# Rescheduling of the projection and feed-forward phase: two-deep prefetch of input chunks, earlier normalisation, and separated PSUM reads and splits of Q and K

A Trainium2 kernel in raw Bass, reviewed for correctness before it was run.

## The reference

~~~python
import numpy as np
import jax
import jax.numpy as jnp
def _softmax(x, axis=-1):
    return jax.nn.softmax(x, axis=axis)
def _gelu(x):
    return jax.nn.gelu(x, approximate=True)
def _silu(x):
    return jax.nn.silu(x)
def _sigmoid(x):
    return jax.nn.sigmoid(x)
def _layernorm(x, axis=-1, eps=1e-05):
    m = jnp.mean(x, axis=axis, keepdims=True)
    v = jnp.var(x, axis=axis, keepdims=True)
    return (x - m) / jnp.sqrt(v + eps)
def _scatter_add(tgt, idx, src, axis=0):
    return tgt.at[idx].add(src)
def _segment_sum(src, seg, n):
    return jax.ops.segment_sum(src, seg, n)
kernel_name = 'mk_prb_d1_jaxref_r4_eceb4e'
def setup_inputs(seed: int=0):
    np.random.seed(seed)
    _w = jnp.asarray
    def _L0_attn_setup():
        import jax, jax.numpy as jnp
        import numpy as np
        import math
        B, T, C = (2, 512, 256)
        H, L = (16, 64)
        DH = C // H
        DHE = DH // 2
        THETA = 10000.0
        def _rope_cache(t, dim):
            inv_freq = 1.0 / THETA ** (jnp.arange(0, dim, 2, dtype=jnp.float32) / dim)
            freqs = jnp.arange(t, dtype=jnp.float32)[:, None] * inv_freq[None, :]
            emb = jnp.concatenate((freqs, freqs), axis=-1)
            return (jnp.cos(emb), jnp.sin(emb))
        def _apply_rope(x, cos, sin):
            x1 = x[..., 0::2]
            x2 = x[..., 1::2]
            rot = jnp.stack((-x2, x1), axis=-1).reshape(x.shape)
            return x * cos[None, None] + rot * sin[None, None]
        key = jax.random.key(seed)
        ks = jax.random.split(key, 10)
        s = 0.02
        return {'x': jax.random.normal(ks[0], (B, T, C), jnp.float32), 'Wq_down': jax.random.normal(ks[1], (C, H * L), jnp.float32) * s, 'Wk_down': jax.random.normal(ks[2], (C, H * L), jnp.float32) * s, 'Wv_down': jax.random.normal(ks[3], (C, H * L), jnp.float32) * s, 'Wq_up_c': jax.random.normal(ks[4], (L, DHE), jnp.float32) * s, 'Wq_up_e': jax.random.normal(ks[5], (L, DHE), jnp.float32) * s, 'Wk_up_c': jax.random.normal(ks[6], (L, DHE), jnp.float32) * s, 'Wk_up_e': jax.random.normal(ks[7], (L, DHE), jnp.float32) * s, 'Wv_up': jax.random.normal(ks[8], (L, DH), jnp.float32) * s, 'Wc': jax.random.normal(ks[9], (C, C), jnp.float32) * s}
    _L0_attn_in = _L0_attn_setup()
    def _L0_ffn_setup():
        import jax, jax.numpy as jnp
        import numpy as np
        EPS = 1e-06
        LN_EPS = 1e-05
        def _absmean_core(W):
            gamma = jnp.mean(jnp.abs(W)) + EPS
            Ws = W / gamma
            Wq = jnp.sign(Ws) * jnp.minimum(jnp.round(jnp.abs(Ws)), 1.0)
            return (Wq, gamma)
        @jax.custom_vjp
        def absmean(W):
            return _absmean_core(W)[0]
        def _absmean_fwd(W):
            Wq, gamma = _absmean_core(W)
            return (Wq, gamma)
        def _absmean_bwd(gamma, g):
            return (g / gamma,)
        absmean.defvjp(_absmean_fwd, _absmean_bwd)
        def layernorm(x, w, b, eps=LN_EPS):
            mu = jnp.mean(x, axis=-1, keepdims=True)
            var = jnp.mean((x - mu) ** 2, axis=-1, keepdims=True)
            return (x - mu) * jax.lax.rsqrt(var + eps) * w + b
        key = jax.random.key(seed)
        k1, k2, k3 = jax.random.split(key, 3)
        d, h = (256, 1024)
        B, T = (8, 512)
        return {'x': jax.random.normal(k1, (B, T, d), jnp.float32), 'W_fc': jax.random.normal(k2, (h, d), jnp.float32), 'ln_w': jnp.ones((h,), jnp.float32), 'ln_b': jnp.zeros((h,), jnp.float32), 'W_proj': jax.random.normal(k3, (d, h), jnp.float32)}
    _L0_ffn_in = _L0_ffn_setup()
    _d = {'L0_attn_x': _L0_attn_in['x'], 'L0_attn_Wq_down': _L0_attn_in['Wq_down'], 'L0_attn_Wk_down': _L0_attn_in['Wk_down'], 'L0_attn_Wv_down': _L0_attn_in['Wv_down'], 'L0_attn_Wq_up_c': _L0_attn_in['Wq_up_c'], 'L0_attn_Wq_up_e': _L0_attn_in['Wq_up_e'], 'L0_attn_Wk_up_c': _L0_attn_in['Wk_up_c'], 'L0_attn_Wk_up_e': _L0_attn_in['Wk_up_e'], 'L0_attn_Wv_up': _L0_attn_in['Wv_up'], 'L0_attn_Wc': _L0_attn_in['Wc'], 'L0_ffn_W_fc': _L0_ffn_in['W_fc'], 'L0_ffn_ln_w': _L0_ffn_in['ln_w'], 'L0_ffn_ln_b': _L0_ffn_in['ln_b'], 'L0_ffn_W_proj': _L0_ffn_in['W_proj']}
    _x0 = _d['L0_attn_x']
    _d['L0_attn_x'] = jax.random.normal(jax.random.fold_in(jax.random.key(seed), 1), (4, 2048, 256), dtype=_x0.dtype)
    del _x0
    return _d
def reference(L0_attn_x, L0_attn_Wq_down, L0_attn_Wk_down, L0_attn_Wv_down, L0_attn_Wq_up_c, L0_attn_Wq_up_e, L0_attn_Wk_up_c, L0_attn_Wk_up_e, L0_attn_Wv_up, L0_attn_Wc, L0_ffn_W_fc, L0_ffn_ln_w, L0_ffn_ln_b, L0_ffn_W_proj):
    def _L0_attn_ref(x, Wq_down, Wk_down, Wv_down, Wq_up_c, Wq_up_e, Wk_up_c, Wk_up_e, Wv_up, Wc):
        import jax, jax.numpy as jnp
        import numpy as np
        import math
        B, T, C = (2, 512, 256)
        H, L = (16, 64)
        DH = C // H
        DHE = DH // 2
        THETA = 10000.0
        def _rope_cache(t, dim):
            inv_freq = 1.0 / THETA ** (jnp.arange(0, dim, 2, dtype=jnp.float32) / dim)
            freqs = jnp.arange(t, dtype=jnp.float32)[:, None] * inv_freq[None, :]
            emb = jnp.concatenate((freqs, freqs), axis=-1)
            return (jnp.cos(emb), jnp.sin(emb))
        def _apply_rope(x, cos, sin):
            x1 = x[..., 0::2]
            x2 = x[..., 1::2]
            rot = jnp.stack((-x2, x1), axis=-1).reshape(x.shape)
            return x * cos[None, None] + rot * sin[None, None]
        b, t, c = x.shape
        q_lat = (x @ Wq_down).reshape(b, t, H, L)
        k_lat = (x @ Wk_down).reshape(b, t, H, L)
        v_lat = (x @ Wv_down).reshape(b, t, H, L)
        q_c = jnp.einsum('bthl,ld->bhtd', q_lat, Wq_up_c)
        q_e = jnp.einsum('bthl,ld->bhtd', q_lat, Wq_up_e)
        k_c = jnp.einsum('bthl,ld->bhtd', k_lat, Wk_up_c)
        k_e = jnp.einsum('bthl,ld->bhtd', k_lat, Wk_up_e)
        v = jnp.einsum('bthl,ld->bhtd', v_lat, Wv_up)
        cos, sin = _rope_cache(t, DHE)
        q = jnp.concatenate([q_c, _apply_rope(q_e, cos, sin)], axis=-1)
        k = jnp.concatenate([k_c, _apply_rope(k_e, cos, sin)], axis=-1)
        scale = 1.0 / math.sqrt(DH)
        scores = jnp.einsum('bhqd,bhkd->bhqk', q, k) * scale
        causal = jnp.tril(jnp.ones((t, t), dtype=bool))
        scores = jnp.where(causal[None, None], scores, -jnp.inf)
        att = jax.nn.softmax(scores, axis=-1)
        y = jnp.einsum('bhqk,bhkd->bhqd', att, v)
        y = y.transpose(0, 2, 1, 3).reshape(b, t, c)
        return y @ Wc
    def _L0_ffn_ref(x, W_fc, ln_w, ln_b, W_proj):
        import jax, jax.numpy as jnp
        import numpy as np
        EPS = 1e-06
        LN_EPS = 1e-05
        def _absmean_core(W):
            gamma = jnp.mean(jnp.abs(W)) + EPS
            Ws = W / gamma
            Wq = jnp.sign(Ws) * jnp.minimum(jnp.round(jnp.abs(Ws)), 1.0)
            return (Wq, gamma)
        @jax.custom_vjp
        def absmean(W):
            return _absmean_core(W)[0]
        def _absmean_fwd(W):
            Wq, gamma = _absmean_core(W)
            return (Wq, gamma)
        def _absmean_bwd(gamma, g):
            return (g / gamma,)
        absmean.defvjp(_absmean_fwd, _absmean_bwd)
        def layernorm(x, w, b, eps=LN_EPS):
            mu = jnp.mean(x, axis=-1, keepdims=True)
            var = jnp.mean((x - mu) ** 2, axis=-1, keepdims=True)
            return (x - mu) * jax.lax.rsqrt(var + eps) * w + b
        h = jnp.einsum('btd,hd->bth', x, absmean(W_fc))
        h = jax.nn.gelu(h, approximate=False)
        h = layernorm(h, ln_w, ln_b)
        return jnp.einsum('bth,dh->btd', h, absmean(W_proj))
    x = L0_attn_x
    xn = _layernorm(x, axis=-1)
    x = x + _L0_attn_ref(xn, L0_attn_Wq_down, L0_attn_Wk_down, L0_attn_Wv_down, L0_attn_Wq_up_c, L0_attn_Wq_up_e, L0_attn_Wk_up_c, L0_attn_Wk_up_e, L0_attn_Wv_up, L0_attn_Wc) + _L0_ffn_ref(xn, L0_ffn_W_fc, L0_ffn_ln_w, L0_ffn_ln_b, L0_ffn_W_proj)
    return x
_drawn_inputs = setup_inputs
def setup_inputs(seed=0):
    import zlib
    import numpy as np
    out = dict(_drawn_inputs(seed))
    spreads = {'L0_ffn_ln_w': (1.0, 0.2), 'L0_ffn_ln_b': (0.0, 0.1)}
    factors = {'L0_attn_Wq_down': 8.0,
     'L0_attn_Wk_down': 8.0,
     'L0_attn_Wv_down': 8.0,
     'L0_attn_Wq_up_c': 8.0,
     'L0_attn_Wq_up_e': 8.0,
     'L0_attn_Wk_up_c': 8.0,
     'L0_attn_Wk_up_e': 8.0,
     'L0_attn_Wv_up': 8.0,
     'L0_attn_Wc': 8.0}
    for name, (base, spread) in spreads.items():
        noise = np.random.default_rng([zlib.crc32(name.encode()), seed]).standard_normal(out[name].shape)
        drawn = base * np.exp(spread * noise) if base else spread * noise
        out[name] = jnp.asarray(drawn.astype(out[name].dtype))
    for name, factor in factors.items():
        out[name] = (out[name] * factor).astype(out[name].dtype)
    return out
~~~

## The kernel before

This version passed the check below.

Parts that the change does not touch are left out, as marked.

~~~python
import concourse.bass as bass
from concourse import mybir
from contextlib import ExitStack
fp32 = mybir.dt.float32
fp16 = mybir.dt.float16
bf16 = mybir.dt.bfloat16
ALU = mybir.AluOpType
ACT = mybir.ActivationFunctionType
AX = mybir.AxisListType
P = 128
B, T, C = 4, 2048, 256
H, L, DH = 16, 64, 16
HID = 1024
CC = C // P
HC = HID // P
CH = 512
NCH = B * T // CH
SUB = CH // P
TC = T // CH
G = 4
NQ = B * H // G
QB = H // G
PARTS = 3
LN_EPS = 1e-5
W_EPS = 1e-6
# ... lines 26 to 46 left out
def make_weights(nc, io, w):
    with ExitStack() as ctx:
        def sb(name, shape, dt=fp32):
            return ctx.enter_context(nc.sbuf_tensor(name, shape, dt))
        def sem(name):
            return ctx.enter_context(nc.semaphore(name))
# ... lines 53 to 73 left out
        tp = [ctx.enter_context(nc.psum_tensor(f"wp_t{i}", [P, CH], fp32)) for i in range(2)]
        fo = [ctx.enter_context(nc.psum_tensor(f"wp_f{i}", [P, CH], fp32)) for i in range(2)]
        th = [ctx.enter_context(nc.psum_tensor(f"wp_h{i}", [P, 1024], fp16)) for i in range(2)]
        sm = ctx.enter_context(nc.psum_tensor("wp_s", [P, CH], fp32))
# ... lines 78 to 117 left out
        def _(pool):
# ... lines 119 to 127 left out
            pool.wait_ge(s_wmax, 1)
            pool.partition_all_reduce(w["wall"][:, :], wmax[:, :], P, bass.bass_isa.ReduceOp.max).then_inc(s_wall, 1)
        @block.vector
        def _(dve):
# ... lines 132 to 134 left out
            dve.wait_ge(s_ff, 32)
            dve.tensor_reduce(out=asum[:, 0:1], in_=fc[:, :, :], axis=AX.XY, op=ALU.add,
                              apply_absolute_value=True).then_inc(s_asum, 1)
            dve.tensor_reduce(out=asum[:, 1:2], in_=pj[:, :, :], axis=AX.XY, op=ALU.add,
                              apply_absolute_value=True).then_inc(s_asum, 1)
            dve.wait_ge(s_up, 16 * 10)
# ... lines 141 to 150 left out
            dve.wait_ge(s_sum, 1)
            me.done(dve.tensor_scalar(thr[:, :], sm[:, 0:2], 0.5 / (HID * C), 0.5 * W_EPS, ALU.mult, ALU.add))
            me.wait()
            me.done(dve.tensor_scalar(nthr[:, :], thr[:, :], -1.0, None, ALU.mult))
            me.wait()
            for n, (raw, neg, ter) in enumerate(((fc, fneg, fter), (pj, pneg, pter))):
                flat = [t[:, :, :].rearrange("p a b -> p (a b)") for t in (raw, neg, ter)]
                me.done(dve.tensor_scalar(flat[1], flat[0], nthr[:, n:n + 1], None, ALU.is_lt))
                me.wait()
                dve.scalar_tensor_tensor(out=flat[2], in0=flat[0], scalar=thr[:, n:n + 1], in1=flat[1],
                                         op0=ALU.is_gt, op1=ALU.subtract).then_inc(s_ter, 1)
            dve.wait_ge(s_misc, 64)
            dve.tensor_reduce(out=wmax[:, :], in_=lnw[:, :], axis=AX.X, op=ALU.max, apply_absolute_value=True)\
                .then_inc(s_wmax, 1)
            dve.wait_ge(s_wall, 1)
            me.done(dve.tensor_scalar(w["wmax"][:, :], w["wall"][:, :], 1e-30, None, ALU.max))
            me.wait()
            me.done(dve.reciprocal(wrec[:, :], w["wmax"][:, :]))
            me.wait()
            me.done(dve.tensor_scalar(w["lnw"][:, :], lnw[:, :], wrec[:, 0:1], None, ALU.mult))
            me.wait()
            for n in range(2):
                dve.wait_ge(s_th, n + 1)
                dve.tensor_copy(w["WF"][:, n, :], th[n % 2][:, :]).then_inc(s_thr, 1)
            for n in range(2):
                dve.wait_ge(s_th, 3 + n)
                for k in range(4):
                    hc = 4 * n + k
                    src = th[n % 2][:, k * C:(k + 1) * C]
                    dve.tensor_copy(w["WP"][:, hc, :], src)
                    dve.tensor_scalar(ww[:, hc, :], src, w["lnw"][:, hc:hc + 1], None, ALU.mult)
                    i = dve.tensor_scalar(wb[:, hc, :], src, lnb[:, hc:hc + 1], None, ALU.mult)
                i.then_inc(s_thr, 1)
            dve.wait_ge(s_cs, 1)
            dve.tensor_scalar(w["NB"][:, :], sm[:, 0:C], -1.0, None, ALU.mult)
            dve.tensor_copy(w["CB"][:, :], sm[:, C:2 * C]).then_inc(s_cs, 1)
        @block.scalar
        def _(act):
            for m in range(3):
# ... lines 190 to 195 left out
                for cc in range(CC):
# ... lines 197 to 201 left out
                    base = m * 2 * P
                    src = fo[cc][:, 0:H * DH].rearrange("p (h e) -> p h e", e=DH)
                    act.activation(w["WQK"][:, cc, base:base + P].rearrange("p (h e) -> p h e", e=8),
                                   src[:, :, 0:8], ACT.Copy, scale=scale)
                    for g in range(2):
                        i = act.activation(
                            w["WQK"][:, cc, base + P + 64 * g:base + P + 64 * (g + 1)].rearrange("p (h d) -> p h d", d=4),
                            src[:, :, 8 + 4 * g:12 + 4 * g], ACT.Copy, scale=scale)
                    i.then_inc(s_for, 1)
        @block.tensor
# ... lines 212 to 253 left out
            i.then_inc(s_cs, 1)
def project_and_feed_forward(nc, io, w, scr):
    with ExitStack() as ctx:
        def sb(name, shape, dt=fp32):
            return ctx.enter_context(nc.sbuf_tensor(name, shape, dt))
        def sem(name):
            return ctx.enter_context(nc.semaphore(name))
        X = [sb(f"x{i}", [P, SUB, C]) for i in range(2)]
        xn = sb("xn", [P, SUB, C])
        xT = sb("xT", [P, CC, CH])
        xh = sb("xh", [P, CC, CH], fp16)
        xl = sb("xl", [P, CC, CH], fp16)
        st6 = sb("st6", [P, SUB, 6])
        mv = sb("mv", [P, SUB, 2])
        ve = sb("ve", [P, SUB])
        rstd = sb("rstd", [P, SUB])
        nmr = sb("nmr", [P, SUB])
        part = [sb(f"part{i}", [P, PARTS, CH], bf16) for i in range(4)]
        rope = sb("rope", [P, CH])
        rot = sb("rot", [P, CH])
        rest = sb("rest", [P, CH])
        Vs = sb("Vs", [P, SUB, C])
        g = sb("g", [P, HC, 2, CH])
        gh = sb("gh", [P, HC, CH], fp16)
        gl = sb("gl", [P, HC, CH], fp16)
        gsum = sb("gsum", [P, 2, CH])
        fst = sb("fst", [P, SUB, 2])
        fmm = sb("fmm", [P, SUB])
        fve = sb("fve", [P, SUB])
        frs = sb("frs", [P, SUB])
        frw = sb("frw", [P, SUB])
        ft = sb("ft", [P, SUB, C])
        xc = sb("xc", [P, SUB, C])
        R = sb("R", [P, SUB, C])
        bank = [ctx.enter_context(nc.psum_tensor(f"bank{i}", [P, CH], fp32)) for i in range(8)]
        x_loaded = [sem(f"x_loaded{i}") for i in range(2)]
        stats_ready = sem("stats_ready")
        rstd_ready = sem("rstd_ready")
        fvar_ready = sem("fvar_ready")
        frs_ready = sem("frs_ready")
        xn_ready = sem("xn_ready")
        xT_in_psum = sem("xT_in_psum")
        xT_ready = sem("xT_ready")
        xl_ready = sem("xl_ready")
        qk_ready = sem("qk_ready")
        high_ready = sem("high_ready")
        qk_read = sem("qk_read")
        part_ready = sem("part_ready")
        part_stored = sem("part_stored")
        v_ready = sem("v_ready")
# ... lines 304 to 307 left out
        gh_ready = sem("gh_ready")
        g2_ready = sem("g2_ready")
        gl_ready = sem("gl_ready")
        gsum_ready = sem("gsum_ready")
        xc_ready = sem("xc_ready")
        ffn_ready = sem("ffn_ready")
        ffn_read = sem("ffn_read")
        R_ready = sem("R_ready")
        R_stored = sem("R_stored")
        steps = sem("dve_steps")
        pool_steps = sem("pool_steps_p")
        hidden_bank = [bank[i] for i in (6, 7, 4, 5)]
        block = ctx.enter_context(nc.Block())
        x_v = io["x"].rearrange("(n s p) c -> n p s c", p=P, s=SUB)
        R_v = scr["R"].rearrange("(n s p) c -> n p s c", p=P, s=SUB)
        V_v = scr["V"].rearrange("n (t s p) c -> n t p s c", p=P, s=SUB)
        qk_v = [scr[m].rearrange("a b (h e) t -> a b h e t", e=DH) for m in ("Q", "K")]
        STORES = 2 * 3 * PARTS
        @block.sync
        def _(sp):
            grant(sp, (R_ready, 1), (R_stored, 16), (v_stored, 16), (part_stored, 16))
            sp.dma_start(X[0][:, :, :], x_v[0]).then_inc(x_loaded[0], 16)
            with sp.Fori(0, NCH // 2) as i2:
                for par in range(2):
                    ch = i2 * 2 + par
                    sp.wait_ge(R_ready, ch + 1)
                    nxt = (ch + 1) % NCH
                    sp.dma_start(X[1 - par][:, None, :, :], x_v[bass.ds(nxt, 1), :, :, :].rearrange("n p s c -> p n s c"))\
                        .then_inc(x_loaded[1 - par], 16)
                    b, t = ch // TC, ch % TC
                    def store_part(m, tile):
                        sp.wait_ge(part_ready, ch * 4 + 2 * m + tile + 1)
                        rows = [(0, P, 0, 8)] if tile == 0 else [(0, 64, 8, 4), (64, 64, 12, 4)]
                        for a in range(PARTS):
                            for p0, n, e0, ne in rows:
                                dst = qk_v[m][a, bass.ds(b, 1), :, e0:e0 + ne, bass.ds(t * CH, CH)]
                                sp.dma_start(dst, part[2 * m + tile][p0:p0 + n, a, :]).then_inc(part_stored, 16)
                    for m in range(2):
                        for tile in range(2):
                            store_part(m, tile)
                    sp.wait_ge(v_read, ch * 2 + 2)
                    for hq in range(QB):
                        sp.dma_start(V_v[bass.ds(b * QB + hq, 1), bass.ds(t, 1), :, :, :].rearrange("n t p s c -> p (n t) s c"),
                                     Vs[:, None, :, hq * G * DH:(hq + 1) * G * DH]).then_inc(v_stored, 16)
                    sp.wait_ge(R_ready, ch + 2)
                    sp.dma_start(R_v[bass.ds(ch, 1), :, :, :].rearrange("n p s c -> p n s c"), R[:, None, :, :])\
                        .then_inc(R_stored, 16)
            sp.wait_ge(x_loaded[0], 16 * (NCH // 2 + 1))
            sp.wait_ge(v_stored, 16 + 16 * QB * NCH)
            sp.wait_ge(part_stored, 16 + 16 * STORES * NCH)
            sp.wait_ge(R_stored, 16 + 16 * NCH)
        @block.gpsimd
        def _(pool):
            me = Steps(pool, pool_steps, HC - 2)
            def rsqrt(out, in_):
                return pool.tensor_tensor(out=out[:, :], in0=in_[:, :], in1=w["mhalf"][:, :], op=ALU.pow)
            pool.wait_ge(stats_ready, 1)
            rsqrt(rstd, ve).then_inc(rstd_ready, 1)
            with pool.Fori(0, NCH // 2) as i2:
                for par in range(2):
                    ch = i2 * 2 + par
                    me.start(ch)
                    pool.wait_ge(x_loaded[par], i2 * 16 + 16)
                    pool.wait_ge(R_ready, ch + 1)
                    pool.tensor_tensor(out=xc[:, :, :], in0=X[par][:, :, :],
                                       in1=w["CB"][:, None, :].to_broadcast([P, SUB, C]), op=ALU.add).then_inc(xc_ready, 1)
                    for hc in range(1, HC):
                        if hc == 4:
                            pool.wait_ge(stats_ready, ch + 2)
                            rsqrt(rstd, ve).then_inc(rstd_ready, 1)
                        pool.wait_ge(g2_ready, ch * HC + hc + 1)
                        if hc > 1:
                            me.wait()
                        i = pool.tensor_tensor(out=gsum[:, :, :], in0=g[:, 0, :, :] if hc == 1 else gsum[:, :, :],
                                               in1=g[:, hc, :, :], op=ALU.add)
                        if hc < HC - 1:
                            me.done(i)
                    i.then_inc(gsum_ready, 1)
                    pool.wait_ge(fvar_ready, ch + 1)
                    rsqrt(frs, fve).then_inc(frs_ready, 1)
                    me.end()
        @block.vector
        def _(dve):
            me = Steps(dve, steps, 19)
            spare = dve.alloc_register("spare_of_dve")
            def stats(x, loaded, count):
                dve.wait_ge(loaded, count)
                for s in range(SUB):
                    i = dve.bn_stats(st6[:, s, :], x[:, s, :])
                me.done(i)
                wait_apart(dve, spare, steps, me.base + me.n, x_loaded[0], 16)
                for s in range(SUB):
                    i = dve.bn_aggr(mv[:, s, :], st6[:, s, :])
                me.done(i)
                me.wait()
                dve.tensor_scalar(ve[:, :], mv[:, :, 1], LN_EPS, None, ALU.add).then_inc(stats_ready, 1)
            def normalise(x, count):
                dve.wait_ge(rstd_ready, count)
                me.done(dve.scalar_tensor_tensor(out=nmr[:, :], in0=mv[:, :, 0], scalar=-1.0, in1=rstd[:, :],
                                                 op0=ALU.mult, op1=ALU.mult))
                me.wait()
                for s in range(SUB):
                    i = dve.tensor_scalar(xn[:, s, :], x[:, s, :], rstd[:, s:s + 1], nmr[:, s:s + 1],
                                          ALU.mult, ALU.add)
                i.then_inc(xn_ready, 1)
            def low_x(turn):
                dve.wait_ge(xT_ready, turn * (2 * CC) + 2 * CC)
                dve.tensor_tensor(out=xl[:, :, :], in0=xT[:, :, :], in1=xh[:, :, :], op=ALU.subtract)\
                    .then_inc(xl_ready, 1)
            def low_g(ch, hc):
                dve.wait_ge(gh_ready, ch * HC + hc + 1)
                dve.scalar_tensor_tensor(out=gl[:, hc, :], in0=g[:, hc, 0, :], scalar=w["lnw"][:, hc:hc + 1],
                                         in1=gh[:, hc, :], op0=ALU.mult, op1=ALU.subtract).then_inc(gl_ready, 1)
            def split_rest(dst):
                me.done(dve.tensor_copy(dst[:, 1, :], rest[:, :]))
                me.wait()
                return dve.tensor_tensor(out=dst[:, 2, :], in0=rest[:, :], in1=dst[:, 1, :], op=ALU.subtract)
            def plain(m, ch):
                dve.wait_ge(part_stored, ch * (16 * STORES) + 16)
                dve.wait_ge(high_ready, ch * 2 + m + 1)
                dve.tensor_tensor(out=rest[:, :], in0=bank[2 * m][:, :], in1=part[2 * m][:, 0, :], op=ALU.subtract)\
                    .then_inc(qk_read, 1)
                dve.wait_ge(qk_read, ch * 4 + 2 * m + 1)
                split_rest(part[2 * m]).then_inc(part_ready, 1)
            def rotated(m, ch, t):
                src, dst = bank[2 * m + 1], part[2 * m + 1]
                dve.wait_ge(qk_ready, ch * 4 + 2 * m + 2)
                dve.tensor_tensor(out=rope[:, :], in0=src[:, :], in1=w["cos"][:, t], op=ALU.mult)
                for p0 in (0, 64):
                    i = dve.tensor_tensor(out=rot[64 - p0:128 - p0, :], in0=src[p0:p0 + 64, :],
                                          in1=w["sin"][p0:p0 + 64, t], op=ALU.mult)
                i.then_inc(qk_read, 1)
                dve.wait_ge(qk_read, ch * 4 + 2 * m + 2)
                me.done(dve.tensor_tensor(out=rope[:, :], in0=rope[:, :], in1=rot[:, :], op=ALU.add))
                me.wait()
                me.done(dve.tensor_copy(dst[:, 0, :], rope[:, :]))
                me.wait()
                me.done(dve.tensor_tensor(out=rest[:, :], in0=rope[:, :], in1=dst[:, 0, :], op=ALU.subtract))
                me.wait()
                split_rest(dst).then_inc(part_ready, 1)
            dve.memset(xn[:, 0, 0:1], 0.0).then_inc(ffn_read, 4)
            stats(X[0], x_loaded[0], 16)
            normalise(X[0], 1)
            low_x(0)
            first = me.n
            with dve.Fori(0, NCH // 2) as i2:
                for par in range(2):
                    ch = i2 * 2 + par
                    me.start(ch)
                    me.base = me.base + first
                    t = bass.ds((ch % TC) * CH, CH)
                    for hc in range(4):
                        low_g(ch, hc)
                    stats(X[1 - par], x_loaded[1 - par], i2 * 16 + 16 + 16 * par)
                    low_g(ch, 4)
                    low_g(ch, 5)
                    plain(0, ch)
                    low_g(ch, 6)
                    low_g(ch, 7)
                    rotated(0, ch, t)
                    dve.wait_ge(xT_in_psum, ch * 2 + 2)
                    normalise(X[1 - par], ch + 2)
                    plain(1, ch)
                    rotated(1, ch, t)
                    low_x(ch + 1)
                    for s in range(SUB):
                        dve.wait_ge(ffn_ready, ch * 4 + s + 1)
                        me.done(dve.tensor_copy(fst[:, s, :], bank[s][:, C:C + 2]))
                        me.wait()
                        dve.scalar_tensor_tensor(out=ft[:, s, :], in0=w["NB"][:, :], scalar=fst[:, s, 0:1],
                                                 in1=bank[s][:, 0:C], op0=ALU.mult, op1=ALU.add).then_inc(ffn_read, 1)
                    me.done(dve.tensor_tensor(out=fmm[:, :], in0=fst[:, :, 0], in1=fst[:, :, 0], op=ALU.mult))
                    me.wait()
                    dve.scalar_tensor_tensor(out=fve[:, :], in0=fst[:, :, 1], scalar=LN_EPS, in1=fmm[:, :],
                                             op0=ALU.add, op1=ALU.subtract).then_inc(fvar_ready, 1)
                    dve.wait_ge(frs_ready, ch + 1)
                    me.done(dve.tensor_scalar(frw[:, :], frs[:, :], w["wmax"][:, 0:1], None, ALU.mult))
                    me.wait()
                    dve.wait_ge(ffn_read, ch * 4 + 8)
                    dve.wait_ge(xc_ready, ch + 1)
                    dve.wait_ge(R_stored, ch * 16 + 16)
                    for s in range(SUB):
                        i = dve.scalar_tensor_tensor(out=R[:, s, :], in0=ft[:, s, :], scalar=frw[:, s:s + 1],
                                                     in1=xc[:, s, :], op0=ALU.mult, op1=ALU.add)
                    i.then_inc(R_ready, 1)
                    me.end()
        @block.scalar
        def _(act):
            def xT_evac(turn):
                for cc in range(CC):
                    act.wait_ge(xT_in_psum, turn * 2 + cc + 1)
                    act.activation(xh[:, cc, :], bank[4 + cc][:, :], ACT.Copy).then_inc(xT_ready, 1)
                    act.activation(xT[:, cc, :], bank[4 + cc][:, :], ACT.Copy).then_inc(xT_ready, 1)
            def high(m, ch):
                act.wait_ge(part_stored, ch * (16 * STORES) + 16)
                act.wait_ge(qk_ready, ch * 4 + 2 * m + 1)
                act.activation(part[2 * m][:, 0, :], bank[2 * m][:, :], ACT.Copy).then_inc(high_ready, 1)
            xT_evac(0)
            with act.Fori(0, NCH) as ch:
                for hc in range(HC + 1):
                    if hc < HC:
# ... lines 509 to 519 left out
                for k in range(2):
                    act.wait_ge(v_ready, ch * 2 + k + 1)
                    act.activation(Vs[:, 2 * k:2 * k + 2, :], bank[4 + k][:, :].rearrange("p (s c) -> p s c", s=2),
                                   ACT.Copy).then_inc(v_read, 1)
                xT_evac(ch + 1)
        @block.tensor
        def _(pe):
            def transposes(turn):
                pe.wait_ge(xn_ready, turn + 1)
                for cc in range(CC):
                    for s in range(SUB):
                        i = pe.transpose(bank[4 + cc][:, s * P:(s + 1) * P], xn[:, s, cc * P:(cc + 1) * P], w["ident"][:, :])
                    i.then_inc(xT_in_psum, 1)
            def down_projection(ch, s):
                pe.wait_ge(qk_read, ch * 4 + s + 1)
                for hc in range(HC):
                    for k, x in enumerate((gh, gl)):
                        pe.matmul(bank[s][:, 0:C], lhsT=x[:, hc, s * P:(s + 1) * P], rhs=w["WP"][:, hc, :],
                                  start=hc + k == 0, stop=hc + k == HC)
            def hidden_means(s):
                for k in range(2):
                    i = pe.matmul(bank[s][:, C + k:C + k + 1], lhsT=gsum[:, k, s * P:(s + 1) * P], rhs=w["mean_col"][:, :],
                                  start=True, stop=True)
                i.then_inc(ffn_ready, 1)
            pe.matmul(bank[6][:, 0:1], lhsT=w["ident"][:, :], rhs=w["ident"][:, 0:1], start=True, stop=True)\
                .then_inc(h_read, 4)
            transposes(0)
            with pe.Fori(0, NCH) as ch:
                pe.wait_ge(xl_ready, ch + 1)
                for hc in range(HC):
# ... lines 550 to 554 left out
                for t in range(4):
                    pe.wait_ge(ffn_read, ch * 4 + t + 1)
                    for cc in range(CC):
                        i = pe.matmul(bank[t][:, :], lhsT=w["WQK"][:, cc, t * P:(t + 1) * P], rhs=xT[:, cc, :],
                                      start=cc == 0, stop=cc == CC - 1)
                    i.then_inc(qk_ready, 1)
                pe.wait_ge(h_read, (ch + 1) * HC + 4)
                for k in range(2):
                    for a in range(2):
                        s = 2 * k + a
                        for cc in range(CC):
                            i = pe.matmul(bank[4 + k][:, a * C:(a + 1) * C], lhsT=xT[:, cc, s * P:(s + 1) * P],
                                          rhs=w["WV"][:, cc, :], start=cc == 0, stop=cc == CC - 1)
                    i.then_inc(v_ready, 1)
# ... lines 569 to 579 left out
ST, SM, PT = 2, 3, 6
SLOTS = 3
UNITS = sum(2 * G * (c + 1) for c in range(TC))
PAIRS = UNITS // 2
DIAG = 2 * SUB * TC
BLOCKS = [(h, t, k) for h in range(G) for t in range(T // P) for k in range(t // SUB + 1)]
NB = len(BLOCKS)
QROWS = (0, 0, 0, 1, 1, 2)
KROWS = (0, 1, 2, 0, 1, 0)
KD = len(QROWS) * DH
LAG = 2
ORDER = [(c, j, CH - P * max(0, j - SUB * c)) for c in range(TC) for j in range(SUB * (c + 1))]
# ... lines 592 to 615 left out
SPREAD = 0.90
TRANSPOSE = PAIRS - 2
PLAN = plan_blocks()
def attention(nc, w, scr):
    with ExitStack() as ctx:
        def sb(name, shape, dt=fp32):
            return ctx.enter_context(nc.sbuf_tensor(name, shape, dt))
        def sem(name):
            return ctx.enter_context(nc.semaphore(name))
        Q = [sb(f"Q{i}", [KD + 2, G, T], bf16) for i in range(SLOTS)]
        K = [sb(f"K{i}", [KD + 2, G, T], bf16) for i in range(SLOTS)]
        Vr = sb("V_raw", [P, T // P, G * DH])
        V = [sb(f"V{i}", [P, T // P, G, 2 * DH]) for i in range(SLOTS)]
        prob = [sb(f"prob{i}", [P, 2, CH]) for i in range(PT)]
        Y = sb("Y", [P, T])
# ... lines 631 to 635 left out
        st = [ctx.enter_context(nc.psum_tensor(f"st{i}", [P, 2, CH], fp32)) for i in range(ST)]
        sm = [ctx.enter_context(nc.psum_tensor(f"sm{i}", [P, CH], fp32)) for i in range(SM)]
        pv = ctx.enter_context(nc.psum_tensor("pv", [P, CH], fp32))
# ... lines 639 to 655 left out
        LOADS = 2 * len(QROWS)
        YS = 2 * G
# ... lines 658 to 665 left out
        def _(sp):
            def load_qk(quad, slot):
                b, hq = quad // QB, quad % QB
                for name, dst, rows in (("Q", Q, QROWS), ("K", K, KROWS)):
                    for r, a in enumerate(rows):
                        src = scr[name].rearrange("a b (q h e) t -> a b q e h t", h=G, e=DH)[a]
                        if isinstance(quad, int):
                            src = src[b, hq]
                        else:
                            src = src[bass.ds(b, 1), bass.ds(hq, 1), :, :, :].rearrange("b q e h t -> (b q e) h t")
                        sp.dma_start(dst[slot][r * DH:(r + 1) * DH, :, :], src).then_inc(qk_loaded[slot], 16)
            def load_v(quad):
                src = scr["V"].rearrange("n (j p) d -> n p j d", p=P)
                src = src[quad] if isinstance(quad, int) else \
                    src[bass.ds(quad, 1), :, :, :].rearrange("n p j d -> (n p) j d")
                sp.dma_start(Vr[:, :, :], src).then_inc(v_loaded, 16)
            def load_m(slot, count):
                sp.wait_ge(sm_read, count * (NB + 1) + SM)
                for r, src in enumerate((mh, ml)):
                    sp.dma_start(Q[slot][KD + r:KD + r + 1, :, :],
                                 src[:, :]).then_inc(m_loaded, 16)
            def body(quad, slot, last):
                if not last:
# ... lines 689 to 694 left out
                for h in range(G):
                    row = quad * (G * DH) + h * DH
                    sp.dma_start(scr["Y"][bass.ds(row, DH), :], Y[2 * DH * h:2 * DH * h + DH, :]).then_inc(y_stored, 16)
                    sp.dma_start(scr["L"][bass.ds(quad * G + h, 1), :],
                                 Y[2 * DH * h + DH:2 * DH * h + DH + 1, :]).then_inc(y_stored, 16)
            grant(sp, (pv_read, 1), (y_stored, 16))
# ... lines 701 to 757 left out
        def _(dve):
            spare = dve.alloc_register("spare_of_dve_a")
            def block_max(g, base, ring):
# ... lines 761 to 763 left out
                if k == t // SUB:
                    wait_apart(dve, spare, sm_ready, base + g + 1, consts, 1)
                    dve.tensor_tensor_reduce(x, x, mask[:, CH - width:], 1.0, -3e38, ALU.add, ALU.max,
                                             pm[:, h, t, k:k + 1]).then_inc(sm_read, 1)
                else:
                    dve.wait_ge(sm_ready, base + g + 1)
                    dve.tensor_reduce(out=pm[:, h, t, k:k + 1], in_=x, axis=AX.X, op=ALU.max).then_inc(sm_read, 1)
            def row_max(quad, base, ring):
# ... lines 772 to 776 left out
                if not isinstance(quad, int):
                    dve.wait_ge(m_loaded, quad * 32)
                dve.tensor_scalar(mh[:, :], x, -1.0, None, ALU.mult).then_inc(mrow_hi, 1)
                dve.wait_ge(mrow_hi, quad + 1)
                dve.scalar_tensor_tensor(out=ml[:, :], in0=x, scalar=-1.0, in1=mh[:, :], op0=ALU.mult, op1=ALU.subtract)\
                    .then_inc(sm_read, 1)
            def maxima(quad, slot):
# ... lines 784 to 797 left out
        def _(pe):
            def scores_for_max(g, quad, slot):
                h, t, k = BLOCKS[g]
                width = block_width(g)
                dst = sm[(slot * (NB + 1) + g) % SM]
                pe.wait_ge(sm_read, quad * (NB + 1) + g + 1)
                pe.matmul(dst[:, 0:width], lhsT=Q[slot][0:KD, h, t * P:(t + 1) * P],
                          rhs=K[slot][0:KD, h, k * CH:k * CH + width], start=True, stop=True).then_inc(sm_ready, 1)
            def transpose_m(quad, slot):
# ... lines 807 to 838 left out
            def body(quad, slot, last):
                pe.wait_ge(m_loaded, quad * 32 + 32)
                pe.wait_ge(v_placed, quad + 1)
                if not last:
                    turn = quad // SLOTS
                    nxt = (slot + 1) % SLOTS
                    pe.wait_ge(qk_loaded[nxt], (turn + (2 if nxt == 0 else 1)) * (16 * LOADS))
                plan = iter(PLAN)
                def next_blocks():
                    for g in () if last else next(plan):
                        scores_for_max(g, quad + 1, nxt)
                for n in range(PAIRS + LAG):
                    for u in (2 * n, 2 * n + 1) if n < PAIRS else ():
                        scores(quad, slot, u)
                        next_blocks()
                    if not last and n == TRANSPOSE:
                        transpose_m(quad + 1, nxt)
                    if n >= LAG:
                        weighted_sums(quad, slot, n - LAG)
                        next_blocks()
            quads(pe, body)
BUFS = 4
def project_out(nc, io, w, scr):
    with ExitStack() as ctx:
        def sb(name, shape, dt=fp32):
            return ctx.enter_context(nc.sbuf_tensor(name, shape, dt))
        def sem(name):
            return ctx.enter_context(nc.semaphore(name))
        Wc = sb("Wc", [P, CC, C])
        ones = sb("ones16", [H, CC, H // CC, DH])
        E = sb("E", [H, CC, H // CC, DH])
        Y = [sb(f"Yt{i}", [P, CC, CH]) for i in range(BUFS)]
# ... lines 871 to 873 left out
        R = [sb(f"Rt{i}", [P, SUB, C]) for i in range(BUFS)]
        out = [sb(f"out{i}", [P, SUB, C]) for i in range(BUFS)]
        pr = [ctx.enter_context(nc.psum_tensor(f"pr{i}", [P, CH], fp32)) for i in range(4)]
        po = [ctx.enter_context(nc.psum_tensor(f"po{i}", [P, 2, C], fp32)) for i in range(4)]
# ... lines 878 to 891 left out
        def chunks(eng, body):
            with eng.Fori(0, NCH // BUFS) as turn:
                for k in range(BUFS):
                    body(turn, turn * BUFS + k, k)
        @block.sync
        def _(sp):
            grant(sp, (added, 2 * BUFS), *((s, 16) for s in out_stored))
            def body(b, ch, t):
                sp.wait_ge(added, ch * 2 + 2)
                sp.dma_start(sums[t][:, None, :], L_v[bass.ds(b, 1), t, :, :].rearrange("b h q -> h b q"))\
                    .then_inc(in_loaded[t], 16)
                sp.dma_start(Y[t][:, None, :, :], Y_v[bass.ds(b, 1), t, :, :, :].rearrange("b p a q -> p b a q"))\
                    .then_inc(in_loaded[t], 16)
                sp.dma_start(R[t][:, None, :, :], R_v[bass.ds(ch, 1), :, :, :].rearrange("n p s c -> p n s c"))\
                    .then_inc(in_loaded[t], 16)
            chunks(sp, body)
# ... lines 908 to 914 left out
        def _(dve):
# ... lines 916 to 918 left out
            def body(turn, ch, k, last=False):
# ... lines 920 to 926 left out
                for j in range(2):
                    dve.wait_ge(projected, ch * 2 + j + 1)
                    dve.tensor_tensor(out=out[k][:, 2 * j:2 * j + 2, :], in0=R[k][:, 2 * j:2 * j + 2, :],
                                      in1=po[2 * (k % 2) + j][:, :, :], op=ALU.add).then_inc(added, 1)
            invert(0, 0)
            with dve.Fori(0, NCH // BUFS - 1) as turn:
                for k in range(BUFS):
                    body(turn, turn * BUFS + k, k)
            for k in range(BUFS):
                body(NCH // BUFS - 1, NCH - BUFS + k, k, k == BUFS - 1)
        @block.scalar
        def _(act):
            def body(turn, ch, k):
                act.wait_ge(added, ch * 2 + 2 * BUFS + 2)
                act.dma_start(O_v[bass.ds(ch, 1), :, :, :].rearrange("n p s c -> p n s c"), out[k][:, None, :, :])\
                    .then_inc(out_stored[k], 16)
            act.dma_start(Wc[:, :, :], io["Wc"].rearrange("(a p) c -> p a c", p=P)).then_inc(wc_loaded, 16)
            chunks(act, body)
            for k in range(BUFS):
                act.wait_ge(out_stored[k], 16 + 16 * (NCH // BUFS))
        @block.tensor
        def _(pe):
# ... lines 949 to 965 left out
            pe.wait_ge(wc_loaded, 16)
            with pe.Fori(0, NCH // BUFS - 1) as turn:
                for k in range(BUFS):
                    body(turn, turn * BUFS + k, k)
            for k in range(BUFS):
                body(NCH // BUFS - 1, NCH - BUFS + k, k, k == BUFS - 1)
def build(nc, io):
    scr = {
        "Q": nc.dram_tensor("scratch_q", (PARTS, B, H * DH, T), bf16).ap(),
        "K": nc.dram_tensor("scratch_k", (PARTS, B, H * DH, T), bf16).ap(),
        "V": nc.dram_tensor("scratch_v", (NQ, T, G * DH), fp32).ap(),
        "R": nc.dram_tensor("scratch_r", (B * T, C), fp32).ap(),
        "Y": nc.dram_tensor("scratch_y", (B * H * DH, T), fp32).ap(),
        "L": nc.dram_tensor("scratch_l", (B * H, T), fp32).ap(),
    }
    with ExitStack() as ctx:
        w = {"ident": ctx.enter_context(nc.sbuf_tensor("ident", [P, P], fp32))}
        with ExitStack() as early:
            for name, shape, dt in (("mhalf", [P, SUB], fp32), ("mean_col", [P, 1], fp32), ("WQK", [P, CC, 4 * P], fp32),
                                    ("lnw", [P, HC], fp32), ("wmax", [P, 1], fp32), ("wall", [P, 1], fp32),
                                    ("WV", [P, CC, C], fp32), ("WF", [P, CC, HID], fp16), ("WP", [P, HC, C], fp16),
                                    ("NB", [P, C], fp32), ("CB", [P, C], fp32), ("cos", [P, T], fp32), ("sin", [P, T], fp32)):
                w[name] = early.enter_context(nc.sbuf_tensor("w" + name, shape, dt))
            make_weights(nc, io, w)
# ... lines 990 to 992 left out
_INS = {"x": "L0_attn_x", "Wq_down": "L0_attn_Wq_down", "Wk_down": "L0_attn_Wk_down", "Wv_down": "L0_attn_Wv_down",
# ... lines 994 to 1004 left out
def kernel(**inputs):
# ... lines 1006 to 1016 left out
    for name, a in arrays.items():
        io[name[3:]] = nc.dram_tensor(name, a.shape, _mybir.dt.from_np(a.dtype), kind="ExternalInput").ap()
    io["out"] = nc.dram_tensor("out_0", arrays["in_x"].shape, _mybir.dt.float32, kind="ExternalOutput").ap()
# ... lines 1020 to 1023 left out
~~~

## The change

The change takes waiting time out of the projection and feed-forward loop. Both input buffers are loaded before the loop, and each is refilled two chunks ahead after GpSimd has formed `xc` from it, so the statistics no longer wait for a load in the same trip. Normalisation of the next chunk moves ahead of the Q/K work. For the second Q/K pair, the Vector engine empties the PSUM banks first, then forms `xl`, and does the bf16 splitting afterwards with a separate `plain_rest` buffer.

~~~diff
--- before.py
+++ after.py
@@ -271,8 +271,9 @@
         part = [sb(f"part{i}", [P, PARTS, CH], bf16) for i in range(4)]
         rope = sb("rope", [P, CH])
         rot = sb("rot", [P, CH])
         rest = sb("rest", [P, CH])
+        plain_rest = sb("plain_rest", [P, CH])
         Vs = sb("Vs", [P, SUB, C])
         g = sb("g", [P, HC, 2, CH])
         gh = sb("gh", [P, HC, CH], fp16)
         gl = sb("gl", [P, HC, CH], fp16)
@@ -325,16 +326,13 @@
         STORES = 2 * 3 * PARTS
         @block.sync
         def _(sp):
             grant(sp, (R_ready, 1), (R_stored, 16), (v_stored, 16), (part_stored, 16))
-            sp.dma_start(X[0][:, :, :], x_v[0]).then_inc(x_loaded[0], 16)
+            for k in range(2):
+                sp.dma_start(X[k][:, :, :], x_v[k]).then_inc(x_loaded[k], 16)
             with sp.Fori(0, NCH // 2) as i2:
                 for par in range(2):
                     ch = i2 * 2 + par
-                    sp.wait_ge(R_ready, ch + 1)
-                    nxt = (ch + 1) % NCH
-                    sp.dma_start(X[1 - par][:, None, :, :], x_v[bass.ds(nxt, 1), :, :, :].rearrange("n p s c -> p n s c"))\
-                        .then_inc(x_loaded[1 - par], 16)
                     b, t = ch // TC, ch % TC
                     def store_part(m, tile):
                         sp.wait_ge(part_ready, ch * 4 + 2 * m + tile + 1)
                         rows = [(0, P, 0, 8)] if tile == 0 else [(0, 64, 8, 4), (64, 64, 12, 4)]
@@ -348,12 +346,16 @@
                     sp.wait_ge(v_read, ch * 2 + 2)
                     for hq in range(QB):
                         sp.dma_start(V_v[bass.ds(b * QB + hq, 1), bass.ds(t, 1), :, :, :].rearrange("n t p s c -> p (n t) s c"),
                                      Vs[:, None, :, hq * G * DH:(hq + 1) * G * DH]).then_inc(v_stored, 16)
+                    sp.wait_ge(xc_ready, ch + 1)
+                    sp.dma_start(X[par][:, None, :, :], x_v[bass.ds((ch + 2) % NCH, 1), :, :, :].rearrange("n p s c -> p n s c"))\
+                        .then_inc(x_loaded[par], 16)
                     sp.wait_ge(R_ready, ch + 2)
                     sp.dma_start(R_v[bass.ds(ch, 1), :, :, :].rearrange("n p s c -> p n s c"), R[:, None, :, :])\
                         .then_inc(R_stored, 16)
-            sp.wait_ge(x_loaded[0], 16 * (NCH // 2 + 1))
+            for k in range(2):
+                sp.wait_ge(x_loaded[k], 16 * (NCH // 2 + 1))
             sp.wait_ge(v_stored, 16 + 16 * QB * NCH)
             sp.wait_ge(part_stored, 16 + 16 * STORES * NCH)
             sp.wait_ge(R_stored, 16 + 16 * NCH)
         @block.gpsimd
@@ -366,16 +368,17 @@
             with pool.Fori(0, NCH // 2) as i2:
                 for par in range(2):
                     ch = i2 * 2 + par
                     me.start(ch)
-                    pool.wait_ge(x_loaded[par], i2 * 16 + 16)
-                    pool.wait_ge(R_ready, ch + 1)
-                    pool.tensor_tensor(out=xc[:, :, :], in0=X[par][:, :, :],
-                                       in1=w["CB"][:, None, :].to_broadcast([P, SUB, C]), op=ALU.add).then_inc(xc_ready, 1)
                     for hc in range(1, HC):
-                        if hc == 4:
+                        if hc == 3:
                             pool.wait_ge(stats_ready, ch + 2)
                             rsqrt(rstd, ve).then_inc(rstd_ready, 1)
+                        if hc == 5:
+                            pool.wait_ge(x_loaded[par], i2 * 16 + 16)
+                            pool.wait_ge(R_ready, ch + 1)
+                            pool.tensor_tensor(out=xc[:, :, :], in0=X[par][:, :, :],
+                                               in1=w["CB"][:, None, :].to_broadcast([P, SUB, C]), op=ALU.add).then_inc(xc_ready, 1)
                         pool.wait_ge(g2_ready, ch * HC + hc + 1)
                         if hc > 1:
                             me.wait()
                         i = pool.tensor_tensor(out=gsum[:, :, :], in0=g[:, 0, :, :] if hc == 1 else gsum[:, :, :],
@@ -417,35 +420,38 @@
             def low_g(ch, hc):
                 dve.wait_ge(gh_ready, ch * HC + hc + 1)
                 dve.scalar_tensor_tensor(out=gl[:, hc, :], in0=g[:, hc, 0, :], scalar=w["lnw"][:, hc:hc + 1],
                                          in1=gh[:, hc, :], op0=ALU.mult, op1=ALU.subtract).then_inc(gl_ready, 1)
-            def split_rest(dst):
+            def split_rest(dst, rest):
                 me.done(dve.tensor_copy(dst[:, 1, :], rest[:, :]))
                 me.wait()
                 return dve.tensor_tensor(out=dst[:, 2, :], in0=rest[:, :], in1=dst[:, 1, :], op=ALU.subtract)
-            def plain(m, ch):
+            def read_plain(m, ch):
                 dve.wait_ge(part_stored, ch * (16 * STORES) + 16)
                 dve.wait_ge(high_ready, ch * 2 + m + 1)
-                dve.tensor_tensor(out=rest[:, :], in0=bank[2 * m][:, :], in1=part[2 * m][:, 0, :], op=ALU.subtract)\
+                dve.tensor_tensor(out=plain_rest[:, :], in0=bank[2 * m][:, :], in1=part[2 * m][:, 0, :], op=ALU.subtract)\
                     .then_inc(qk_read, 1)
+            def split_plain(m, ch):
                 dve.wait_ge(qk_read, ch * 4 + 2 * m + 1)
-                split_rest(part[2 * m]).then_inc(part_ready, 1)
-            def rotated(m, ch, t):
-                src, dst = bank[2 * m + 1], part[2 * m + 1]
+                split_rest(part[2 * m], plain_rest).then_inc(part_ready, 1)
+            def read_rotated(m, ch, t):
+                src = bank[2 * m + 1]
                 dve.wait_ge(qk_ready, ch * 4 + 2 * m + 2)
                 dve.tensor_tensor(out=rope[:, :], in0=src[:, :], in1=w["cos"][:, t], op=ALU.mult)
                 for p0 in (0, 64):
                     i = dve.tensor_tensor(out=rot[64 - p0:128 - p0, :], in0=src[p0:p0 + 64, :],
                                           in1=w["sin"][p0:p0 + 64, t], op=ALU.mult)
                 i.then_inc(qk_read, 1)
+            def split_rotated(m, ch):
+                dst = part[2 * m + 1]
                 dve.wait_ge(qk_read, ch * 4 + 2 * m + 2)
                 me.done(dve.tensor_tensor(out=rope[:, :], in0=rope[:, :], in1=rot[:, :], op=ALU.add))
                 me.wait()
                 me.done(dve.tensor_copy(dst[:, 0, :], rope[:, :]))
                 me.wait()
                 me.done(dve.tensor_tensor(out=rest[:, :], in0=rope[:, :], in1=dst[:, 0, :], op=ALU.subtract))
                 me.wait()
-                split_rest(dst).then_inc(part_ready, 1)
+                split_rest(dst, rest).then_inc(part_ready, 1)
             dve.memset(xn[:, 0, 0:1], 0.0).then_inc(ffn_read, 4)
             stats(X[0], x_loaded[0], 16)
             normalise(X[0], 1)
             low_x(0)
@@ -455,22 +461,27 @@
                     ch = i2 * 2 + par
                     me.start(ch)
                     me.base = me.base + first
                     t = bass.ds((ch % TC) * CH, CH)
-                    for hc in range(4):
+                    for hc in range(2):
                         low_g(ch, hc)
                     stats(X[1 - par], x_loaded[1 - par], i2 * 16 + 16 + 16 * par)
-                    low_g(ch, 4)
+                    for hc in range(2, 5):
+                        low_g(ch, hc)
+                    dve.wait_ge(xT_in_psum, ch * 2 + 2)
+                    normalise(X[1 - par], ch + 2)
                     low_g(ch, 5)
-                    plain(0, ch)
+                    read_plain(0, ch)
+                    split_plain(0, ch)
                     low_g(ch, 6)
                     low_g(ch, 7)
-                    rotated(0, ch, t)
-                    dve.wait_ge(xT_in_psum, ch * 2 + 2)
-                    normalise(X[1 - par], ch + 2)
-                    plain(1, ch)
-                    rotated(1, ch, t)
+                    read_rotated(0, ch, t)
+                    split_rotated(0, ch)
+                    read_plain(1, ch)
+                    read_rotated(1, ch, t)
                     low_x(ch + 1)
+                    split_plain(1, ch)
+                    split_rotated(1, ch)
                     for s in range(SUB):
                         dve.wait_ge(ffn_ready, ch * 4 + s + 1)
                         me.done(dve.tensor_copy(fst[:, s, :], bank[s][:, C:C + 2]))
                         me.wait()
~~~

## The check

The check is the build for the chip, then a run in the instruction-level simulator with its race detector on. The run must end, and the outputs must be finite and agree with the reference within bounds. The ways it can end:

A. it passes
B. a data race: two accesses to the same memory (SBUF, PSUM or DRAM) that nothing orders, a PSUM bank conflict among them
C. a semaphore race: a wait that different increments can meet, or an increment or clear that is not ordered with a wait and can change what the wait sees
D. deadlock or hang: instructions wait on each other for ever, whether the build finds the cycle, the simulator stops, or the run times out
E. NaN or inf turns up in an output or on the way
F. wrong values: finite, but they differ from the reference by more than the check allows
G. a read of memory that was never written or still holds another tile's data, or an access out of bounds
H. the build refuses the kernel: no space, an operand or instruction that the hardware rules do not allow, or a check of the builder such as low-precision accumulation
I. the chip stops the program with an error

## The review, before the run

**X buffers and `x_loaded`.** NCH is 16. Chunk 2·i2+k sits in `X[k]` once `x_loaded[k]` reaches 16·i2+16.
- Pool waits `i2 * 16 + 16` on `x_loaded[par]`, which matches.
- `stats` waits `i2 * 16 + 16 + 16 * par` on the other buffer. For par=1 that is 16·i2+32, the initial load plus i2+1 refills, the last being chunk 2·i2+2. This matches.
- Each semaphore ends at 16+16·8=144, which is the final wait. Both buffers are now waited for before their space is released.
- The next refill of a buffer needs `xc_ready`, behind Pool's wait on the previous load. One semaphore therefore never has two DMAs in flight.

**Refill against readers.** `sp.wait_ge(xc_ready, ch + 1)` orders the DMA after Pool's read. The Vector engine's reads of that chunk came one trip earlier, or in the prologue for chunk 0. They are ordered by `xn_ready`, the transposes, ScalarE and `g2_ready`, which Pool awaits for hc=1..4 before `xc`. Trip 0 is covered although `R_ready` is granted there.

**Pool order.** The `R_ready` wait moved from the top of the trip to hc==5, so `gsum` writes at hc=1..4 lose it. They must still follow the previous trip's `hidden_means` reads on TensorE. Pool's previous trip ends with `pool.wait_ge(fvar_ready, ch + 1)`, and `fvar_ready` follows all four `ffn_ready` waits. That closes it. `xc` itself still waits for `R_ready`.

**Earlier `normalise`.** `xn_ready` now precedes `low_g` 5..7, so it no longer orders those reads of `g` and `gh` before ScalarE's next-trip writes. TensorE's `pe.wait_ge(xl_ready, ch + 1)` at the top of each trip still does, because `low_x(ch + 1)` comes after all `low_g` calls. The overwrite of `xn` is guarded by `dve.wait_ge(xT_in_psum, ch * 2 + 2)`. `rstd` and `ve` remain ordered by `stats_ready` and `rstd_ready`.

**Splits after `low_x`.** `split_plain(1)` and `split_rotated(1)` write only `part[2]`, `part[3]`, `rest` and `rope`. The next trip's `high` and `read_plain` wait for all 18 stores through `part_stored`.
- `plain_rest` survives `read_rotated(1)`, which writes `rope` and `rot`.
- Those two were last read in `split_rotated(0)`, with `me.wait()` after each read.
- `qk_read` and `part_ready` keep their order: plain 0, rotated 0, plain 1, rotated 1. Waits of 4ch+3 and 4ch+4 still name the right instruction.

**PSUM.** `read_plain` still waits for `high_ready`, so ScalarE has left that bank. `down_projection` waits for `qk_read` per bank. Earlier transposes into banks 4 and 5 need TensorE's wait on the V evacuation, which lies in omitted lines. The old `xn_ready` never implied that evacuation, so such a wait must already exist.

**Deadlock.** `normalise` needs Pool at hc==3, which needs `stats` (now after `low_g` 1) and `g2_ready` for hc≤2. None needs later Vector work. `low_x(ch + 1)` needs the transposes and V evacuation, which do not wait for this trip's splits after `low_x`. SP's refill for trip ch+1 needs only trip ch−1 events.

**Step counts.** Vector: 2+1+2+8+4+1+1=19. Pool: six steps for hc=1..6, equal to HC−2. Both are unchanged.

**Space and numerics.** The phase uses about 139 KiB per partition before the added 2 KiB, against about 208 KiB usable by the Trainium skill's SBUF page. The arithmetic is unchanged, and every new buffer is written before it is read.

The place deserving least trust is the moved wait and the moved increment (`R_ready` in Pool, `xn_ready` on Vector), since other buffers could have leaned on them silently. The visible chains replace both.

A 0.88, B 0.05, C 0.02, D 0.02, E 0.005, F 0.01, G 0.005, H 0.01, I 0.00

Forecast: A

## The result

The version passed the check.

## An earlier try

An earlier version of this change failed with a data race:

~~~text
RaceCondition: Single-core race (core 0)
WRITE(rest) without proper synchronization with prior op READ(rest) which is DVE instruction #102, but this WRITE is only synchronized with DVE instructions through #101.
Prior Instruction I-996 : DVE TensorTensor wait:S[dve_steps]>=R[DVE_tmp_993] out=[dt.bfloat16@part1_set+1024:[[1536, 128], [1, 512]]] in=[dt.float32@rest_set:[[512, 128], [1, 512]], dt.bfloat16@part1_set+512:[[1536, 128], [1, 512]]] op=AluOpType.subtract  update:S[part_ready]++1
Current Instruction I-999 : DVE TensorTensor wait:S[high_ready]>=R[DVE_tmp_912] out=[dt.float32@rest_set:[[512, 128], [1, 512]]] in=[dt.float32@bank2_set:[[512, 128], [1, 512]], dt.bfloat16@part2_set:[[1536, 128], [1, 512]]] op=AluOpType.subtract  update:S[qk_read]++1
~~~

From that version to this one:

~~~diff
--- before.py
+++ after.py
@@ -266,18 +266,19 @@
         st6 = sb("st6", [P, SUB, 6])
         mv = sb("mv", [P, SUB, 2])
         ve = sb("ve", [P, SUB])
         rstd = sb("rstd", [P, SUB])
         nmr = sb("nmr", [P, SUB])
         part = [sb(f"part{i}", [P, PARTS, CH], bf16) for i in range(4)]
         rope = sb("rope", [P, CH])
         rot = sb("rot", [P, CH])
         rest = sb("rest", [P, CH])
+        plain_rest = sb("plain_rest", [P, CH])
         Vs = sb("Vs", [P, SUB, C])
         g = sb("g", [P, HC, 2, CH])
         gh = sb("gh", [P, HC, CH], fp16)
         gl = sb("gl", [P, HC, CH], fp16)
         gsum = sb("gsum", [P, 2, CH])
         fst = sb("fst", [P, SUB, 2])
         fmm = sb("fmm", [P, SUB])
         fve = sb("fve", [P, SUB])
         frs = sb("frs", [P, SUB])
@@ -414,48 +415,48 @@
                 i.then_inc(xn_ready, 1)
             def low_x(turn):
                 dve.wait_ge(xT_ready, turn * (2 * CC) + 2 * CC)
                 dve.tensor_tensor(out=xl[:, :, :], in0=xT[:, :, :], in1=xh[:, :, :], op=ALU.subtract)\
                     .then_inc(xl_ready, 1)
             def low_g(ch, hc):
                 dve.wait_ge(gh_ready, ch * HC + hc + 1)
                 dve.scalar_tensor_tensor(out=gl[:, hc, :], in0=g[:, hc, 0, :], scalar=w["lnw"][:, hc:hc + 1],
                                          in1=gh[:, hc, :], op0=ALU.mult, op1=ALU.subtract).then_inc(gl_ready, 1)
-            def split_rest(dst):
+            def split_rest(dst, rest):
                 me.done(dve.tensor_copy(dst[:, 1, :], rest[:, :]))
                 me.wait()
                 return dve.tensor_tensor(out=dst[:, 2, :], in0=rest[:, :], in1=dst[:, 1, :], op=ALU.subtract)
             def read_plain(m, ch):
                 dve.wait_ge(part_stored, ch * (16 * STORES) + 16)
                 dve.wait_ge(high_ready, ch * 2 + m + 1)
-                dve.tensor_tensor(out=rest[:, :], in0=bank[2 * m][:, :], in1=part[2 * m][:, 0, :], op=ALU.subtract)\
+                dve.tensor_tensor(out=plain_rest[:, :], in0=bank[2 * m][:, :], in1=part[2 * m][:, 0, :], op=ALU.subtract)\
                     .then_inc(qk_read, 1)
             def split_plain(m, ch):
                 dve.wait_ge(qk_read, ch * 4 + 2 * m + 1)
-                split_rest(part[2 * m]).then_inc(part_ready, 1)
+                split_rest(part[2 * m], plain_rest).then_inc(part_ready, 1)
             def read_rotated(m, ch, t):
                 src = bank[2 * m + 1]
                 dve.wait_ge(qk_ready, ch * 4 + 2 * m + 2)
                 dve.tensor_tensor(out=rope[:, :], in0=src[:, :], in1=w["cos"][:, t], op=ALU.mult)
                 for p0 in (0, 64):
                     i = dve.tensor_tensor(out=rot[64 - p0:128 - p0, :], in0=src[p0:p0 + 64, :],
                                           in1=w["sin"][p0:p0 + 64, t], op=ALU.mult)
                 i.then_inc(qk_read, 1)
             def split_rotated(m, ch):
                 dst = part[2 * m + 1]
                 dve.wait_ge(qk_read, ch * 4 + 2 * m + 2)
                 me.done(dve.tensor_tensor(out=rope[:, :], in0=rope[:, :], in1=rot[:, :], op=ALU.add))
                 me.wait()
                 me.done(dve.tensor_copy(dst[:, 0, :], rope[:, :]))
                 me.wait()
                 me.done(dve.tensor_tensor(out=rest[:, :], in0=rope[:, :], in1=dst[:, 0, :], op=ALU.subtract))
                 me.wait()
-                split_rest(dst).then_inc(part_ready, 1)
+                split_rest(dst, rest).then_inc(part_ready, 1)
             dve.memset(xn[:, 0, 0:1], 0.0).then_inc(ffn_read, 4)
             stats(X[0], x_loaded[0], 16)
             normalise(X[0], 1)
             low_x(0)
             first = me.n
             with dve.Fori(0, NCH // 2) as i2:
                 for par in range(2):
                     ch = i2 * 2 + par
                     me.start(ch)
~~~

## Which parts matter

Each of these was run through the same check:

- the change without its part at lines 329 to 336 (from `sp.dma_start(X[0][:, :, :], x_v[0]).then_inc(x_loaded[0], 16)`) of the kernel before: failed with a data race ("RaceCondition: Single-core race (core 0) / WRITE(x0) without proper synchronization with prior op WRITE(x0) that updates x_loaded0 to 32, but this WRITE only waited on x_loaded0 >= 16. Both are SDMA packets (numbered per (queue, engine) ring, over the whole run, in the order their producers registered them): prior is packets on HWDGE queue of SP (qSPDynamicHW) engines 0,1,2,3,4,5,6,7,8,9,10,11,12,13,14,15 (#43 on engine 0); current is packets on HWDGE queue of SP (qSPDynamicHW) engines 0,1,2,3,4,5,6,7,8,9,10,11,12,13,14,15 (#45 on engine 0): same ring (e")

## Why

**Reuse of the `rest` buffer.** The earlier try decides this place. With one shared `rest`, the final subtract of `split_rotated(0, ch)` reads `rest` and writes the third slice of `part1`. The next Vector work in code order is `read_plain(1, ch)`, which wrote `rest` again. The detector reported that write as ordered only through #101, while the read was #102.

The two waits in `read_plain` could not help. `part_stored, ch * (16 * STORES) + 16` covers the stores of earlier trips, and `high_ready` comes from ScalarE, which does not wait for that subtract. In the kernel before, `normalise` stood between `rotated(0, ch, t)` and `plain(1, ch)`. Its `me.wait()` on a later Vector instruction supplied the order. Moving `normalise` earlier took that away.

Now `read_plain` writes `plain_rest`. Its previous reader is `split_plain(0, ch)`, and all the `me.wait()` calls of `split_rotated(0, ch)` lie between the two. `rest` is next written by the third instruction of `split_rotated(1, ch)`, after two `me.wait()` calls in that function. Across the trip end, `split_plain(1, ch)` is followed by `split_rotated(1, ch)` with the same waits.

**One load stream per X buffer.** The run without the part at lines 329 to 336 keeps the old load at the top of the trip beside the new refill. Counted out, the prologue brings `x_loaded[0]` to 16. The refill at the end of trip 0 brings it to 32. The old load of trip 1 then writes `X[0]` after `R_ready` 2, which promises only that trip 0's result is done. That matches the tool text: the prior write "updates x_loaded0 to 32", and only 16 had been waited for.

In the full change the refill is the only load in the loop. Each refill follows `sp.wait_ge(xc_ready, ch + 1)`, behind Pool's wait for the load before it. A wait for `ch` would be met in trip 0 before any `xc` is formed, so it would not order the refill of `X[0]` after Pool's read (not run).

**Refill against the Vector reads.** Pool passes `pool.wait_ge(stats_ready, ch + 2)` at hc==3, before `xc` at hc==5. That `stats_ready` comes from a `stats` call placed after `normalise` of `X[par]` in Vector order, with an `me.wait()` inside. So both Vector readers of `X[par]` are finished when `xc_ready` rises. Placing `xc` before hc==3 would lose this visible chain (not run).

**Moved waits.** `gsum` no longer starts behind `R_ready`. Pool's previous trip ends on `fvar_ready`, which follows all four `ffn_ready` waits and so the TensorE reads of `gsum`. `low_x(ch + 1)` still follows every `low_g`, so `pe.wait_ge(xl_ready, ch + 1)` still separates the Vector engine's `g` and `gh` reads of one trip from the next trip's TensorE work.

**PSUM reads taken early.** `read_plain(1)` and `read_rotated(1)` raise `qk_read` in the order 4ch+3, 4ch+4 on one engine. The later waits for these values therefore still mean the intended reads.

**Not settled.** No run isolates the move of `normalise`, the move of `xc`, or `low_x` ahead of the splits. Parts of the ScalarE and TensorE chains are in omitted lines. For these the pass is the evidence.

## On a chip

The pass shows nothing about time on a chip, which is what the reordering is for. By the Trainium skill's page "SBUF — State Buffer", a Vector instruction with two SBUF inputs and a GpSimd instruction that reads SBUF lock each other out of the shared read port, so the moved `xc` add and the `gsum` adds may stall Vector work or be stalled by it. No timing run is shown.

## The review in hindsight

The forecast was right. The deciding steps were the count of `x_loaded` (16, then one refill per two trips, never two loads of one buffer in flight) and the search for what replaced the order lost with the moved `R_ready` wait and the moved `xn_ready` increment. The run without lines 329 to 336 confirms that two loads in flight on one buffer was a real danger.

There is one real gap. The review says "`plain_rest` survives `read_rotated(1)`" and checks `rope` and `rot` against their previous readers, but never checks `plain_rest` or `rest` against theirs. That write after read, from `split_rotated(0)` to `read_plain(1)`, is where the earlier try failed. The review noticed that moving `normalise` removed an order through `xn_ready`, but not that it also removed the `me.wait()` between `rotated(0)` and `plain(1)`. The two waits of `read_plain` show that neither covers a read earlier in the same trip. The conclusion held because `plain_rest` has the waits of `split_rotated(0)` in between.

The refill was closed by a long chain through omitted lines. The `stats_ready` wait at hc==3 closes it in visible code.

## What to carry to other kernels

When a block moves out from between two others on one engine, list the waits inside it and ask which buffers its neighbours share. In the earlier try a moved `normalise` took away the only order between a read of `rest` and the next write of it. Program order on the Vector engine did not satisfy the race detector for that write after read. When a prefetch replaces an older load, check that the old load is gone and that two loads into the same bytes of a buffer are never in flight together.
